# A change to a kernel

A Trainium2 kernel in Tile for eight cores. Each change is traced through the code before it is run; then its result is given, and at the end why.

## The inputs

From the reference program:

~~~python
kernel_name = 'mk_seq_preln_d1_jaxref_r4_826e3a'
_drawn_inputs = setup_float32
def setup_float32(seed: int=0):
    np.random.seed(seed)
    _w = jnp.asarray
    def _L0_attn_setup():
        import jax, jax.numpy as jnp
        import numpy as np
        import math
        B, N, E, D = (4, 2048, 256, 64)
        key = jax.random.key(0)
        kx, kq, kk, kv, ko = jax.random.split(key, 5)
        x = jax.random.normal(kx, (B, N, E), dtype=jnp.float32)
        wq = jnp.sign(jax.random.normal(kq, (D, E), dtype=jnp.float32)) / math.sqrt(E)
        wk = jnp.sign(jax.random.normal(kk, (D, E), dtype=jnp.float32)) / math.sqrt(E)
        wv = jnp.sign(jax.random.normal(kv, (D, E), dtype=jnp.float32)) / math.sqrt(E)
        wo = jnp.sign(jax.random.normal(ko, (E, D), dtype=jnp.float32)) / math.sqrt(D)
        return {'x': x, 'wq': wq, 'wk': wk, 'wv': wv, 'wo': wo}
    _L0_attn_in = _L0_attn_setup()
    def _L0_ffn_setup():
        import jax, jax.numpy as jnp
        import numpy as np
        import math
        BETA = 0.9
        THRESHOLD = 1.0
        NUM_STEPS = 5
        ALPHA = 2.0
        @jax.custom_vjp
        def spike_fn(u):
            return (u > 0).astype(u.dtype)
        def _spike_fwd(u):
            return (spike_fn(u), u)
        def _spike_bwd(u, g):
            s = jnp.pi / 2.0 * ALPHA * u
            return (g * (ALPHA / 2.0) / (1.0 + s * s),)
        spike_fn.defvjp(_spike_fwd, _spike_bwd)
        key = jax.random.key(0)
        k1, k2, k3 = jax.random.split(key, 3)
        n_embd = 256
        x = jax.random.normal(k1, (4, 512, n_embd), dtype=jnp.float32)
        W_fc = jax.random.normal(k2, (4 * n_embd, n_embd), dtype=jnp.float32) / math.sqrt(n_embd)
        W_proj = jax.random.normal(k3, (n_embd, 4 * n_embd), dtype=jnp.float32) / math.sqrt(4 * n_embd)
        return {'x': x, 'W_fc': W_fc, 'W_proj': W_proj}
    _L0_ffn_in = _L0_ffn_setup()
    _d = {'L0_attn_x': _L0_attn_in['x'], 'L0_attn_wq': _L0_attn_in['wq'], 'L0_attn_wk': _L0_attn_in['wk'], 'L0_attn_wv': _L0_attn_in['wv'], 'L0_attn_wo': _L0_attn_in['wo'], 'L0_ffn_W_fc': _L0_ffn_in['W_fc'], 'L0_ffn_W_proj': _L0_ffn_in['W_proj']}
    _x0 = _d['L0_attn_x']
    _d['L0_attn_x'] = jax.random.normal(jax.random.fold_in(jax.random.key(0), 1), (8, 1024, 256), dtype=_x0.dtype)
    del _x0
    return _d
def setup_float32(seed=0):
    import zlib
    import numpy as np
    out = dict(_drawn_inputs(seed))
    spreads = {}
    factors = {}
    for name, (base, spread) in spreads.items():
        noise = np.random.default_rng([zlib.crc32(name.encode()), seed]).standard_normal(out[name].shape)
        drawn = base * np.exp(spread * noise) if base else spread * noise
        out[name] = jnp.asarray(drawn.astype(out[name].dtype))
    for name, factor in factors.items():
        out[name] = (out[name] * factor).astype(out[name].dtype)
    return out
def setup_inputs():
    return {k: jnp.asarray(v).astype(jnp.bfloat16) for k, v in setup_float32(0).items()}
~~~

## The kernel

This version passes the check below.

~~~python
import math
from contextlib import ExitStack
import concourse.tile as tile
from concourse import mybir
from concourse.bass_types import dram_disjoint_views
from concourse.libnrt import logical_to_physical_core_id
from concourse.masks import make_identity
from concourse.replica_groups import PhysicalAddress, get_dma_mask_from_physical
BF = mybir.dt.bfloat16
F32 = mybir.dt.float32
ALU = mybir.AluOpType
ACT = mybir.ActivationFunctionType
AX = mybir.AxisListType
ENG = mybir.EngineType
N_TOK = 1024
E = 256
D = 64
F = 1024
NT = 8
NCH = 4
EPS = 1e-5
ROUNDS = [(j * E, E) for j in range(NT - 1)] + [(7 * E, 128), (7 * E + 128, 128)]
def spike_thresholds():
    s = sum(0.9**i for i in range(5))
    need = [1.0, 1.0 + 0.9, 1.0 + 0.81 + 1.0, 1.0 + 0.81 + 0.9 + 1.0, 1.0 + 0.729 + 0.81 + 0.9 + 1.0]
    return [v / s for v in need]
def input_shard_spec():
    return {"L0_attn_x": (("core_a", "core_b", "hbm"), None, None)}
def flat(ap):
    return ap.rearrange("p a b -> p (a b)")
def kernel(tc: tile.TileContext, ins: dict, outs: list) -> None:
    nc = tc.nc
    x, out = ins["L0_attn_x"], outs[0]
    xv = x[0].rearrange("(p j) e -> p j e", j=NT)
    views = dram_disjoint_views(out[:, :, :], len(ROUNDS))
    thr = spike_thresholds()
    with (
        tc.sbuf_pool(name="w", bufs=1) as wp,
        tc.sbuf_pool(name="work", bufs=2) as wk,
        tc.psum_pool(name="pu", bufs=2) as pu,
        tc.psum_pool(name="px", bufs=2) as px,
        tc.psum_pool(name="py", bufs=2) as py,
    ):
        recv = [wp.tile([128, 8, n], BF, name=f"recv{r}") for r, (_, n) in enumerate(ROUNDS)]
        x_sb = wp.tile([128, NT, E], BF, name="x")
        wkv_n = wp.tile([128, E], BF, name="wkv_n")
        wq_n = wp.tile([64, E], BF, name="wq_n")
        wo_n = wp.tile([128, 2, D], BF, name="wo_n")
        wfc_n = wp.tile([128, 8, E], BF, name="wfc_n")
        wpj_n = wp.tile([128, 2, F], BF, name="wpj_n")
        ident = wp.tile([128, 128], BF, name="ident")
        warm = wp.tile([128, 512], BF, name="warm")
        wkvT = wp.tile([128, 2, 129], BF, name="wkvT")
        wqT = wp.tile([128, 2, D], BF, name="wqT")
        woT = wp.tile([64, E], BF, name="woT")
        wom = wp.tile([64, 1], BF, name="wom")
        wkv_c = wp.tile([128, E], BF, name="wkv_c")
        wq_c = wp.tile([64, E], BF, name="wq_c")
        junk = wp.tile([128, E], BF, name="junk")
        sm = wp.tile([128, 4], F32, name="sm")
        one = wp.tile([128, 1], F32, name="one")
        xT = wp.tile([128, 2, N_TOK], BF, name="xT")
        ss1 = wp.tile([128, NT], F32, name="ss1")
        junk2 = wp.tile([128, E], BF, name="junk2")
        msq = wp.tile([128, NT], F32, name="msq")
        dev = wp.tile([128, NT], F32, name="dev")
        r2 = wp.tile([128, NT], F32, name="r2")
        r1 = wp.tile([128, NT], F32, name="r1")
        k_sb = wp.tile([128, NT, D], BF, name="k_sb")
        v_sb = wp.tile([128, NT, D], BF, name="v_sb")
        q_sb = wp.tile([128, NT, D + 1], BF, name="q_sb")
        qT = wp.tile([65, N_TOK], BF, name="qT")
        eT = wp.tile([64, D], BF, name="eT")
        u_raw = wp.tile([65, E], BF, name="u_raw")
        u_cen = wp.tile([65, E], BF, name="u_cen")
        u_mean = wp.tile([65, 1], BF, name="u_mean")
        negm2 = wp.tile([128, NT], F32, name="negm2")
        wfcT = wp.tile([128, 8, 2, 128], BF, name="wfcT")
        wpjT = wp.tile([128, 8, E], BF, name="wpjT")
        x1T = [wp.tile([128, 2, 256], BF, name=f"x1T{c}") for c in range(NCH)]
        x1f = [wp.tile([128, 2, E], BF, name=f"x1f{c}") for c in range(NCH)]
        ss2 = wp.tile([128, NT], F32, name="ss2")
        rr = wp.tile([128, NT], F32, name="rr")
        def bank(pool):
            return pool.tile([128, 1024 if pool is pu else 512], F32, name="bank_" + pool.name)
        with tc.manual_schedule(engines={ENG.PE, ENG.Activation, ENG.DVE, ENG.Pool}), ExitStack() as stack:
            nc.sync.dma_start(out=x_sb[:, 0:4, :], in_=xv[:, 0:4, :])
            nc.sync.dma_start(out=wkv_n[0:64, :], in_=ins["L0_attn_wk"][:, :])
            nc.sync.dma_start(out=wkv_n[64:128, :], in_=ins["L0_attn_wv"][:, :])
            nc.sync.dma_start(out=x_sb[:, 4:8, :], in_=xv[:, 4:8, :])
            nc.sync.dma_start(out=wq_n[:], in_=ins["L0_attn_wq"][:, :])
            nc.sync.dma_start(out=wo_n[:], in_=ins["L0_attn_wo"].rearrange("(c p) d -> p c d", p=128))
            nc.sync.dma_start(out=wfc_n[:], in_=ins["L0_ffn_W_fc"].rearrange("(j p) e -> p j e", p=128))
            nc.sync.dma_start(out=wpj_n[:], in_=ins["L0_ffn_W_proj"].rearrange("(c p) f -> p c f", p=128))
            make_identity(nc, ident[:])
            nc.vector.memset(warm[:], 0.0)
            nc.vector.memset(one[:], 1.0)
            nc.scalar.activation(sm[:, 3:4], one[:], ACT.Sqrt)
            nc.vector.memset(wkvT[:, :, 128:129], -1.0 / E)
            nc.vector.memset(u_raw[64:65, :], 0.0)
            nc.vector.memset(u_cen[64:65, :], 1.0)
            nc.vector.memset(u_mean[64:65, :], 1.0)
            collective = tc.collective(
                replica_groups=[list(range(8))], shared_outs=[t[:] for t in recv], sems=len(ROUNDS) + 1
            )
            cc = stack.enter_context(collective)
            def fill(ap, n):
                for _ in range(n):
                    nc.tensor.matmul(ap, warm[:, 0:128], warm[:], start=True, stop=True)
            xps = {}
            kv = {}
            def x_transpose(c):
                xps[c] = bank(px)
                if c == 0:
                    fill(xps[c][:], 5)
                ps = xps[c][:].bitcast(BF)
                for i in range(2):
                    for k in range(2):
                        o = (k * 2 + i) * 128
                        nc.tensor.transpose(ps[:, o : o + 128], x_sb[:, 2 * c + i, k * 128 : (k + 1) * 128], ident[:])
            def x_evac(c):
                s = slice(c * 256, (c + 1) * 256)
                src = xps[c][:].bitcast(BF)[:, 0:512].rearrange("p (k t) -> p k t", k=2)
                nc.vector.tensor_copy(xT[:, :, s], src)
            def x_square(j):
                if j in (6, 7):
                    nc.vector.tensor_tensor_reduce(
                        junk2[:], x_sb[:, j, :], x_sb[:, j, :], 1.0, 0.0, ALU.mult, ALU.add, ss1[:, j : j + 1]
                    )
                else:
                    nc.scalar.activation(junk[:], x_sb[:, j, :], ACT.Square, accum_out=ss1[:, j : j + 1])
            def project(c):
                h, o = c // 2, (c % 2) * 2
                if o == 0:
                    kv[h] = bank(pu)
                for i in range(2):
                    j = 2 * c + i
                    b = (o + i) * 256
                    for k in range(2):
                        nc.tensor.matmul(
                            kv[h][:, b : b + 129], xT[:, k, j * 128 : (j + 1) * 128], wkvT[:, k, :], start=(k == 0), stop=(k == 1)
                        )
            def half_view(h):
                return kv[h][:].rearrange("p (i n) -> p i n", i=4), slice(4 * h, 4 * h + 4)
            def half_stats(h):
                v, s = half_view(h)
                nc.scalar.activation(msq[:, s], v[:, :, 128], ACT.Square, scale=16.0)
                nc.vector.scalar_tensor_tensor(
                    dev[:, s], ss1[:, s], E * EPS, msq[:, s], op0=ALU.add, op1=ALU.subtract
                )
                nc.vector.reciprocal(r2[:, s], dev[:, s])
            def half_k(h):
                v, s = half_view(h)
                nc.scalar.copy(k_sb[:, s, :], v[:, :, 0:D])
                nc.scalar.copy(q_sb[:, s, D], v[:, :, 128])
            def half_v(h):
                v, s = half_view(h)
                nc.vector.tensor_tensor(
                    v_sb[:, s, :], v[:, :, D : 2 * D], r2[:, s].unsqueeze(2).to_broadcast([128, 4, D]), op=ALU.mult
                )
            def half_r(h):
                s = slice(4 * h, 4 * h + 4)
                nc.scalar.activation(r1[:, s], r2[:, s], ACT.Sqrt)
            wps = bank(py)
            wpb = wps[:].bitcast(BF)
            x_transpose(0)
            x_transpose(1)
            for j in range(4):
                x_square(j)
            nc.scalar.activation(junk[0:64, :], wq_n[:], ACT.Copy, accum_out=sm[0:64, 1:2])
            x_square(4)
            x_square(5)
            nc.gpsimd.tensor_scalar(wq_c[:], wq_n[:], float(E), sm[0:64, 1:2], op0=ALU.mult, op1=ALU.subtract)
            nc.vector.reduce_sum(sm[:, 0:1], wkv_n[:], axis=AX.X)
            x_evac(0)
            nc.vector.tensor_scalar(wkv_c[:], wkv_n[:], float(E), sm[:, 0:1], op0=ALU.mult, op1=ALU.subtract)
            x_evac(1)
            for k in range(2):
                nc.tensor.transpose(wpb[:, k * 128 : (k + 1) * 128], wkv_c[:, k * 128 : (k + 1) * 128], ident[:])
            x_square(6)
            nc.vector.tensor_copy(wkvT[:, :, 0:128], wpb[:, 0:256].rearrange("p (k n) -> p k n", k=2))
            x_square(7)
            x_transpose(2)
            project(0)
            x_transpose(3)
            x_evac(2)
            x_evac(3)
            project(1)
            half_stats(0)
            half_k(0)
            project(2)
            project(3)
            half_v(0)
            for k in range(2):
                nc.tensor.transpose(wpb[0:64, 512 + k * 128 : 512 + (k + 1) * 128], wo_n[:, k, :], ident[:])
            for k in range(2):
                nc.tensor.transpose(wpb[:, 256 + k * 64 : 256 + (k + 1) * 64], wq_c[:, k * 128 : (k + 1) * 128], ident[0:64, 0:64])
            half_stats(1)
            nc.vector.tensor_copy(flat(wqT[:]), wpb[:, 256:384])
            half_k(1)
            half_v(1)
            half_r(0)
            nc.scalar.activation(woT[:], wpb[0:64, 512:768], ACT.Copy, accum_out=sm[0:64, 2:3])
            nc.gpsimd.tensor_scalar(wom[:], sm[0:64, 2:3], -1.0 / E, None, op0=ALU.mult)
            wfps = bank(pu)[:].bitcast(BF)
            def wfc_transpose(f):
                for k in range(2):
                    o = (f * 2 + k) * 128
                    nc.tensor.transpose(wfps[:, o : o + 128], wfc_n[:, f, k * 128 : (k + 1) * 128], ident[:])
            def wfc_evac(f, n, copy):
                copy(wfcT[:, f : f + n].rearrange("p a b c -> p (a b c)"), wfps[:, f * 256 : (f + n) * 256])
            for f in range(4):
                wfc_transpose(f)
            wfc_evac(0, 2, nc.scalar.copy)
            half_r(1)
            qps = bank(px)
            for j in range(NT):
                for k in range(2):
                    nc.tensor.matmul(
                        qps[:, j * D : (j + 1) * D], xT[:, k, j * 128 : (j + 1) * 128], wqT[:, k, :], start=(k == 0), stop=(k == 1)
                    )
            eu = bank(px)
            for j in range(NT):
                nc.tensor.matmul(eu[0:64, 0:64], v_sb[:, j, :], k_sb[:, j, :], start=(j == 0), stop=(j == NT - 1))
            def q_scale(h):
                s = slice(4 * h, 4 * h + 4)
                nc.vector.tensor_tensor(
                    q_sb[:, s, 0:D],
                    qps[:, h * 256 : (h + 1) * 256].rearrange("p (i d) -> p i d", i=4),
                    r1[:, s].unsqueeze(2).to_broadcast([128, 4, D]),
                    op=ALU.mult,
                )
            qtp = [bank(py), None]
            def q_transpose(j):
                if j == 4:
                    qtp[1] = bank(py)
                ps = qtp[j // 4][:].bitcast(BF)
                o = (j % 4) * 128
                nc.tensor.transpose(ps[0:65, o : o + 128], q_sb[:, j, :], ident[:])
            def q_evac(j, n):
                ps = qtp[j // 4][:].bitcast(BF)
                o = (j % 4) * 128
                nc.scalar.copy(qT[:, j * 128 : (j + n) * 128], ps[0:65, o : o + n * 128])
            def wpj_transpose(g):
                ps = bank(py)[:].bitcast(BF)
                for i in range(4):
                    for k in range(2):
                        f = 4 * g + i
                        o = (i * 2 + k) * 128
                        nc.tensor.transpose(ps[:, o : o + 128], wpj_n[:, k, f * 128 : (f + 1) * 128], ident[:])
                return ps
            q_scale(0)
            for f in (4, 5):
                wfc_transpose(f)
            nc.scalar.activation(eT[:], eu[0:64, 0:64], ACT.Copy, scale=math.sqrt(3.0 / D) * 2.0**-12)
            q_scale(1)
            q_transpose(0)
            q_transpose(1)
            nc.tensor.matmul(eu[0:64, 64 : 64 + E], eT[:], woT[:], start=True, stop=True)
            nc.tensor.matmul(eu[0:64, 320:321], eT[:], wom[:], start=True, stop=True)
            q_evac(0, 2)
            nc.vector.tensor_scalar(u_cen[0:64, :], eu[0:64, 64 : 64 + E], eu[0:64, 320:321], None, op0=ALU.add)
            for f in (6, 7):
                wfc_transpose(f)
            for j in range(4, NT):
                q_transpose(j)
            wfc_evac(2, 2, nc.scalar.copy)
            nc.scalar.copy(u_raw[0:64, :], eu[0:64, 64 : 64 + E])
            nc.scalar.copy(u_mean[0:64, :], eu[0:64, 320:321])
            xa = {}
            us = {}
            hs = {}
            ys = {}
            yb = {}
            mk = {}
            def attn(c):
                a, b = bank(px), bank(px)
                for k in range(2):
                    nc.tensor.matmul(
                        a[:, k * 256 : (k + 1) * 256],
                        u_cen[:, k * 128 : (k + 1) * 128],
                        qT[:, c * 256 : (c + 1) * 256],
                        start=True,
                        stop=True,
                    )
                xa[c] = a, b
                for i in range(2):
                    j = 2 * c + i
                    nc.tensor.matmul(
                        b[:, i * 256 : (i + 1) * 256], qT[:, j * 128 : (j + 1) * 128], u_raw[:], start=True, stop=True
                    )
            def x1_transposed(c):
                a = xa[c][0]
                step = 1 if c == 0 else 2
                for k in range(0, 2, step):
                    nc.vector.tensor_tensor(
                        x1T[c][:, k : k + step, :],
                        a[:, k * 256 : (k + step) * 256].rearrange("p (k t) -> p k t", k=step),
                        xT[:, k : k + step, c * 256 : (c + 1) * 256],
                        op=ALU.add,
                    )
            ats = {}
            def attn_evac(c):
                ats[c] = wk.tile([128, 512], F32, name="at")
                nc.scalar.copy(ats[c][:], xa[c][1][:])
            def resid(j):
                c, i = j // 2, j % 2
                nc.gpsimd.tensor_tensor(x1f[c][:, i, :], ats[c][:, i * E : (i + 1) * E], x_sb[:, j, :], op=ALU.add)
            def stats2(j):
                c, i = j // 2, j % 2
                nc.scalar.activation(
                    junk[:], x1f[c][:, i, :], ACT.Square, bias=negm2[:, j : j + 1], accum_out=ss2[:, j : j + 1]
                )
            def rr2(c):
                s = slice(2 * c, 2 * c + 2)
                nc.vector.tensor_scalar(rr[:, s], ss2[:, s], 1.0 / E, EPS, op0=ALU.mult, op1=ALU.add)
                nc.vector.reciprocal(rr[:, s], rr[:, s])
            def ffn1(c, g, pieces=1):
                if g == 0:
                    hs[c] = wk.tile([128, 8, 256], BF, name="hs")
                u = bank(pu)
                def mm(k, i):
                    nc.tensor.matmul(
                        u[:, i * 256 : (i + 1) * 256],
                        wfcT[:, 4 * g + i, k, :],
                        x1T[c][:, k, :],
                        start=(k == 0 and i % 2 == 0),
                        stop=(k == 1 and i % 2 == 1),
                    )
                if c == 0 and g == 0:
                    for k in range(2):
                        for i in range(4):
                            mm(k, i)
                else:
                    for h in range(2):
                        for k in range(2):
                            for i in range(2):
                                mm(k, 2 * h + i)
                ru = wk.tile([128, 1024], BF, name="ru")
                w = 1024 // pieces
                for p in range(pieces):
                    nc.scalar.activation(ru[:, p * w : (p + 1) * w], u[:, p * w : (p + 1) * w], ACT.Relu)
                return ru
            def square(c, g, ru, pieces=1):
                h = flat(hs[c][:, 4 * g : 4 * g + 4, :])
                w = 1024 // pieces
                for p in range(pieces):
                    s = slice(p * w, (p + 1) * w)
                    nc.vector.tensor_tensor(h[:, s], ru[:, s], ru[:, s], op=ALU.mult)
            def ffn2(c, i, c0=0, n=E):
                y = bank(py)
                for f in range(8):
                    nc.tensor.matmul(
                        y[:, 0:n], hs[c][:, f, i * 128 : (i + 1) * 128], wpjT[:, f, c0 : c0 + n], start=(f == 0), stop=(f == 7)
                    )
                if i == 0:
                    yb[c] = wk.tile([128, 2, E], BF, name="yb")
                j = 2 * c + i
                nc.scalar.activation(yb[c][:, i, c0 : c0 + n], y[:, 0:n], ACT.Copy, scale=rr[:, j : j + 1])
            def masks(j, c0=0, n=E):
                m = [wk.tile([128, n], BF, name=f"m{k}_{n}") for k in range(5)]
                for k in range(5):
                    nc.vector.tensor_scalar(
                        m[k][:], yb[j // 2][:, j % 2, c0 : c0 + n], thr[k], 0.2, op0=ALU.is_gt, op1=ALU.mult
                    )
                return m
            def count(j):
                m = masks(j)
                nc.gpsimd.tensor_tensor(m[0][:], m[0][:], x1f[j // 2][:, j % 2, :], op=ALU.add)
                nc.gpsimd.tensor_tensor(m[0][:], m[0][:], m[1][:], op=ALU.add)
                nc.vector.tensor_tensor(m[2][:], m[2][:], m[3][:], op=ALU.add)
                return m
            def count2(m):
                nc.vector.tensor_tensor(m[2][:], m[2][:], m[4][:], op=ALU.add)
            def count3(j, m):
                nc.vector.tensor_tensor(recv[j][:, 0, :], m[0][:], m[2][:], op=ALU.add)
            def sum_pe(r, j, m, c0=0, n=E):
                acc = bank(px)
                for k in range(6):
                    src = x1f[j // 2][:, j % 2, c0 : c0 + n] if k == 0 else m[k - 1][:]
                    nc.tensor.matmul(acc[:, 0:n], ident[:], src, start=(k == 0), stop=(k == 5))
                nc.scalar.copy(recv[r][:, 0, :], acc[:, 0:n])
            def send(r):
                c0, n = ROUNDS[r]
                of = views[r].rearrange("r (p j) e -> p r (j e)", j=NT)
                for arm in tc.SwitchCoreId([ENG.Pool, ENG.SP]):
                    rank = arm.logical % 8
                    base = arm.logical - rank
                    me = arm.pa.phys
                    node = arm.node_id_4
                    dst = logical_to_physical_core_id(base, node)
                    if rank:
                        pa = PhysicalAddress.from_phys(dst, node_id=node)
                        mask = get_dma_mask_from_physical(me, dst)
                        cc.remote_dma(
                            recv[r][:, rank, :],
                            recv[r][:, 0, :],
                            remote_sem=cc.sems[r],
                            pid=pa.pnc,
                            routing_id=pa.rid,
                            dma_engine_mask=mask,
                            local_sem=cc.sems[len(ROUNDS)],
                        )
                        if r == len(ROUNDS) - 1:
                            cc.wait_inc(
                                cc.sems[len(ROUNDS)],
                                len(ROUNDS) * mask.bit_count(),
                                acquire_for_writing=[t[:, 0, :] for t in recv],
                                block_collective=True,
                            )
                    else:
                        if r == 0:
                            cc.wait_entry_barrier(synchronizes=[t[:] for t in recv])
                        num = sum(
                            get_dma_mask_from_physical(logical_to_physical_core_id(base + s, node), me).bit_count()
                            for s in range(1, 8)
                        )
                        nc.sync.dma_start(out=of[:, 0, c0 : c0 + n], in_=recv[r][:, 0, :])
                        cc.wait_inc(cc.sems[r], num, acquire=[recv[r][:, 1:8, :]])
                        nc.sync.dma_start(out=of[:, 1:8, c0 : c0 + n], in_=recv[r][:, 1:8, :])
            def mean2():
                mp = bank(py)
                for j in range(NT):
                    nc.tensor.matmul(mp[:, j : j + 1], qT[:, j * 128 : (j + 1) * 128], u_mean[:], start=True, stop=True)
                nc.vector.tensor_copy(negm2[:], mp[:, 0:NT])
            attn(0)
            x1_transposed(0)
            for j in (2, 3):
                q_transpose(j)
            q_evac(2, 2)
            q_evac(4, 4)
            wfc_evac(4, 4, nc.vector.tensor_copy)
            attn_evac(0)
            resid(0)
            ru = ffn1(0, 0)
            resid(1)
            attn(1)
            x1_transposed(1)
            square(0, 0, ru)
            wps = wpj_transpose(0)
            nc.vector.tensor_copy(flat(wpjT[:, 0:4]), wps[:])
            attn_evac(1)
            ru = ffn1(0, 1)
            mean2()
            wps = wpj_transpose(1)
            nc.vector.tensor_copy(flat(wpjT[:, 4:8]), wps[:])
            square(0, 1, ru)
            stats2(0)
            resid(2)
            stats2(1)
            rr2(0)
            resid(3)
            for c in (1, 2):
                for g in range(2):
                    j = 2 * c - 3 + g
                    if j >= 0:
                        m = count(j)
                    ru = ffn1(c, g)
                    if g == 0:
                        attn(c + 1)
                        x1_transposed(c + 1)
                    stats2(2 * c + g)
                    if g == 1:
                        rr2(c)
                        attn_evac(c + 1)
                    if j >= 0:
                        count2(m)
                    square(c, g, ru)
                    if c == 2 and g == 0:
                        resid(5)
                    if g == 1:
                        resid(2 * c + 2)
                    if j >= 0:
                        count3(j, m)
                        send(j)
                    ffn2(c - 1, g)
            resid(7)
            m = count(3)
            ru = ffn1(3, 0)
            stats2(6)
            stats2(7)
            count2(m)
            square(3, 0, ru)
            count3(3, m)
            send(3)
            ffn2(2, 0)
            ru = ffn1(3, 1, pieces=2)
            m = count(4)
            square(3, 1, ru, pieces=2)
            count2(m)
            rr2(3)
            count3(4, m)
            send(4)
            ffn2(2, 1)
            m = count(5)
            ffn2(3, 0)
            count2(m)
            m6 = masks(6)
            count3(5, m)
            send(5)
            ffn2(3, 1, 0, 128)
            m7 = masks(7, 0, 128)
            ffn2(3, 1, 128, 128)
            sum_pe(6, 6, m6)
            send(6)
            sum_pe(7, 7, m7, 0, 128)
            send(7)
            m7 = masks(7, 128, 128)
            sum_pe(8, 7, m7, 128, 128)
            send(8)
~~~

## The check

Each version is built for the chip and then run in the instruction-level simulator with its race detector on. The run must end, and the outputs must be finite and agree with the reference within bounds. A version can fail by a data race, a semaphore race, a deadlock, NaN or inf, wrong values, a read of memory that it has not written, or a refusal by the build. The simulator fills memory that was never written with NaN and refuses most reads of bytes that still belong to an earlier tile. Tile gives a tile its slot at its first write; tiles of one tag take their slots in the order in which the code first writes them, while other ready work may be reordered; a deadlock over slots is found when the kernel is built.

## Change 1, to the kernel above

~~~diff
--- before.py
+++ after.py
@@ -19,7 +19,7 @@
 NT = 8
 NCH = 4
 EPS = 1e-5
-ROUNDS = [(j * E, E) for j in range(NT - 1)] + [(7 * E, 128), (7 * E + 128, 128)]
+ROUNDS = [(j * E, E) for j in range(NT)]
 def spike_thresholds():
     s = sum(0.9**i for i in range(5))
     need = [1.0, 1.0 + 0.9, 1.0 + 0.81 + 1.0, 1.0 + 0.81 + 0.9 + 1.0, 1.0 + 0.729 + 0.81 + 0.9 + 1.0]
@@ -74,6 +74,7 @@
         u_raw = wp.tile([65, E], BF, name="u_raw")
         u_cen = wp.tile([65, E], BF, name="u_cen")
         u_mean = wp.tile([65, 1], BF, name="u_mean")
+        um = wp.tile([64, 1], F32, name="um")
         negm2 = wp.tile([128, NT], F32, name="negm2")
         wfcT = wp.tile([128, 8, 2, 128], BF, name="wfcT")
         wpjT = wp.tile([128, 8, E], BF, name="wpjT")
@@ -85,9 +86,9 @@
             return pool.tile([128, 1024 if pool is pu else 512], F32, name="bank_" + pool.name)
         with tc.manual_schedule(engines={ENG.PE, ENG.Activation, ENG.DVE, ENG.Pool}), ExitStack() as stack:
             nc.sync.dma_start(out=x_sb[:, 0:4, :], in_=xv[:, 0:4, :])
-            nc.sync.dma_start(out=wkv_n[0:64, :], in_=ins["L0_attn_wk"][:, :])
-            nc.sync.dma_start(out=wkv_n[64:128, :], in_=ins["L0_attn_wv"][:, :])
+            nc.scalar.dma_start(out=wkv_n[0:64, :], in_=ins["L0_attn_wk"][:, :])
             nc.sync.dma_start(out=x_sb[:, 4:8, :], in_=xv[:, 4:8, :])
+            nc.scalar.dma_start(out=wkv_n[64:128, :], in_=ins["L0_attn_wv"][:, :])
             nc.sync.dma_start(out=wq_n[:], in_=ins["L0_attn_wq"][:, :])
             nc.sync.dma_start(out=wo_n[:], in_=ins["L0_attn_wo"].rearrange("(c p) d -> p c d", p=128))
             nc.sync.dma_start(out=wfc_n[:], in_=ins["L0_ffn_W_fc"].rearrange("(j p) e -> p j e", p=128))
@@ -123,7 +124,7 @@
                 src = xps[c][:].bitcast(BF)[:, 0:512].rearrange("p (k t) -> p k t", k=2)
                 nc.vector.tensor_copy(xT[:, :, s], src)
             def x_square(j):
-                if j in (6, 7):
+                if j in (3, 6, 7):
                     nc.vector.tensor_tensor_reduce(
                         junk2[:], x_sb[:, j, :], x_sb[:, j, :], 1.0, 0.0, ALU.mult, ALU.add, ss1[:, j : j + 1]
                     )
@@ -165,27 +166,26 @@
             wpb = wps[:].bitcast(BF)
             x_transpose(0)
             x_transpose(1)
-            for j in range(4):
+            x_square(3)
+            for j in (0, 1, 2, 4, 5):
                 x_square(j)
-            nc.scalar.activation(junk[0:64, :], wq_n[:], ACT.Copy, accum_out=sm[0:64, 1:2])
-            x_square(4)
-            x_square(5)
-            nc.gpsimd.tensor_scalar(wq_c[:], wq_n[:], float(E), sm[0:64, 1:2], op0=ALU.mult, op1=ALU.subtract)
-            nc.vector.reduce_sum(sm[:, 0:1], wkv_n[:], axis=AX.X)
             x_evac(0)
+            x_evac(1)
+            nc.vector.tensor_scalar(junk2[:], wkv_n[:], 1.0, 0.0, op0=ALU.mult, op1=ALU.add, accum_out=sm[:, 0:1])
+            x_transpose(2)
+            x_square(6)
             nc.vector.tensor_scalar(wkv_c[:], wkv_n[:], float(E), sm[:, 0:1], op0=ALU.mult, op1=ALU.subtract)
-            x_evac(1)
+            x_square(7)
             for k in range(2):
                 nc.tensor.transpose(wpb[:, k * 128 : (k + 1) * 128], wkv_c[:, k * 128 : (k + 1) * 128], ident[:])
-            x_square(6)
-            nc.vector.tensor_copy(wkvT[:, :, 0:128], wpb[:, 0:256].rearrange("p (k n) -> p k n", k=2))
-            x_square(7)
-            x_transpose(2)
-            project(0)
             x_transpose(3)
             x_evac(2)
+            nc.scalar.activation(junk[0:64, :], wq_n[:], ACT.Copy, accum_out=sm[0:64, 1:2])
+            nc.gpsimd.tensor_scalar(wq_c[:], wq_n[:], float(E), sm[0:64, 1:2], op0=ALU.mult, op1=ALU.subtract)
+            nc.vector.tensor_copy(wkvT[:, :, 0:128], wpb[:, 0:256].rearrange("p (k n) -> p k n", k=2))
+            project(0)
+            project(1)
             x_evac(3)
-            project(1)
             half_stats(0)
             half_k(0)
             project(2)
@@ -200,19 +200,21 @@
             half_k(1)
             half_v(1)
             half_r(0)
-            nc.scalar.activation(woT[:], wpb[0:64, 512:768], ACT.Copy, accum_out=sm[0:64, 2:3])
-            nc.gpsimd.tensor_scalar(wom[:], sm[0:64, 2:3], -1.0 / E, None, op0=ALU.mult)
+            half_r(1)
             wfps = bank(pu)[:].bitcast(BF)
+            wpps = bank(pu)[:].bitcast(BF)
             def wfc_transpose(f):
                 for k in range(2):
                     o = (f * 2 + k) * 128
                     nc.tensor.transpose(wfps[:, o : o + 128], wfc_n[:, f, k * 128 : (k + 1) * 128], ident[:])
             def wfc_evac(f, n, copy):
                 copy(wfcT[:, f : f + n].rearrange("p a b c -> p (a b c)"), wfps[:, f * 256 : (f + n) * 256])
-            for f in range(4):
-                wfc_transpose(f)
-            wfc_evac(0, 2, nc.scalar.copy)
-            half_r(1)
+            def wpj_transpose(f):
+                for k in range(2):
+                    o = (f * 2 + k) * 128
+                    nc.tensor.transpose(wpps[:, o : o + 128], wpj_n[:, k, f * 128 : (f + 1) * 128], ident[:])
+            def wpj_evac(f, n, copy):
+                copy(flat(wpjT[:, f : f + n]), wpps[:, f * 256 : (f + n) * 256])
             qps = bank(px)
             for j in range(NT):
                 for k in range(2):
@@ -241,32 +243,31 @@
                 ps = qtp[j // 4][:].bitcast(BF)
                 o = (j % 4) * 128
                 nc.scalar.copy(qT[:, j * 128 : (j + n) * 128], ps[0:65, o : o + n * 128])
-            def wpj_transpose(g):
-                ps = bank(py)[:].bitcast(BF)
-                for i in range(4):
-                    for k in range(2):
-                        f = 4 * g + i
-                        o = (i * 2 + k) * 128
-                        nc.tensor.transpose(ps[:, o : o + 128], wpj_n[:, k, f * 128 : (f + 1) * 128], ident[:])
-                return ps
+            nc.scalar.activation(woT[:], wpb[0:64, 512:768], ACT.Copy, accum_out=sm[0:64, 2:3])
+            nc.gpsimd.tensor_scalar(wom[:], sm[0:64, 2:3], -1.0 / E, None, op0=ALU.mult)
+            for f in range(4):
+                wfc_transpose(f)
             q_scale(0)
-            for f in (4, 5):
-                wfc_transpose(f)
             nc.scalar.activation(eT[:], eu[0:64, 0:64], ACT.Copy, scale=math.sqrt(3.0 / D) * 2.0**-12)
-            q_scale(1)
-            q_transpose(0)
-            q_transpose(1)
             nc.tensor.matmul(eu[0:64, 64 : 64 + E], eT[:], woT[:], start=True, stop=True)
             nc.tensor.matmul(eu[0:64, 320:321], eT[:], wom[:], start=True, stop=True)
+            for j in range(4):
+                q_transpose(j)
+            wfc_evac(0, 2, nc.scalar.copy)
+            q_scale(1)
+            nc.vector.tensor_scalar(u_cen[0:64, 0:128], eu[0:64, 64:192], eu[0:64, 320:321], None, op0=ALU.add)
             q_evac(0, 2)
-            nc.vector.tensor_scalar(u_cen[0:64, :], eu[0:64, 64 : 64 + E], eu[0:64, 320:321], None, op0=ALU.add)
-            for f in (6, 7):
+            nc.scalar.copy(um[0:64, :], eu[0:64, 320:321])
+            nc.scalar.activation(u_cen[0:64, 128:256], eu[0:64, 192:320], ACT.Identity, bias=um[0:64, :])
+            for f in range(4, 8):
                 wfc_transpose(f)
             for j in range(4, NT):
                 q_transpose(j)
-            wfc_evac(2, 2, nc.scalar.copy)
+            wfc_evac(2, 2, nc.vector.tensor_copy)
             nc.scalar.copy(u_raw[0:64, :], eu[0:64, 64 : 64 + E])
             nc.scalar.copy(u_mean[0:64, :], eu[0:64, 320:321])
+            for f in range(4):
+                wpj_transpose(f)
             xa = {}
             us = {}
             hs = {}
@@ -303,9 +304,8 @@
             def attn_evac(c):
                 ats[c] = wk.tile([128, 512], F32, name="at")
                 nc.scalar.copy(ats[c][:], xa[c][1][:])
-            def resid(j):
-                c, i = j // 2, j % 2
-                nc.gpsimd.tensor_tensor(x1f[c][:, i, :], ats[c][:, i * E : (i + 1) * E], x_sb[:, j, :], op=ALU.add)
+            def resid(c):
+                nc.gpsimd.tensor_tensor(flat(x1f[c][:]), ats[c][:], flat(x_sb[:, 2 * c : 2 * c + 2, :]), op=ALU.add)
             def stats2(j):
                 c, i = j // 2, j % 2
                 nc.scalar.activation(
@@ -347,22 +347,25 @@
                 for p in range(pieces):
                     s = slice(p * w, (p + 1) * w)
                     nc.vector.tensor_tensor(h[:, s], ru[:, s], ru[:, s], op=ALU.mult)
-            def ffn2(c, i, c0=0, n=E):
-                y = bank(py)
-                for f in range(8):
+            def ffn2_part(c, i, f0, f1):
+                if f0 == 0:
+                    ys[c, i] = bank(py)
+                for f in range(f0, f1):
                     nc.tensor.matmul(
-                        y[:, 0:n], hs[c][:, f, i * 128 : (i + 1) * 128], wpjT[:, f, c0 : c0 + n], start=(f == 0), stop=(f == 7)
-                    )
+                        ys[c, i][:, 0:E], hs[c][:, f, i * 128 : (i + 1) * 128], wpjT[:, f, :], start=(f == 0), stop=(f == 7)
+                    )
+            def y_evac(c, i):
                 if i == 0:
                     yb[c] = wk.tile([128, 2, E], BF, name="yb")
                 j = 2 * c + i
-                nc.scalar.activation(yb[c][:, i, c0 : c0 + n], y[:, 0:n], ACT.Copy, scale=rr[:, j : j + 1])
-            def masks(j, c0=0, n=E):
-                m = [wk.tile([128, n], BF, name=f"m{k}_{n}") for k in range(5)]
+                nc.scalar.activation(yb[c][:, i, :], ys[c, i][:, 0:E], ACT.Copy, scale=rr[:, j : j + 1])
+            def ffn2(c, i):
+                ffn2_part(c, i, 0, 8)
+                y_evac(c, i)
+            def masks(j):
+                m = [wk.tile([128, E], BF, name=f"m{k}") for k in range(5)]
                 for k in range(5):
-                    nc.vector.tensor_scalar(
-                        m[k][:], yb[j // 2][:, j % 2, c0 : c0 + n], thr[k], 0.2, op0=ALU.is_gt, op1=ALU.mult
-                    )
+                    nc.vector.tensor_scalar(m[k][:], yb[j // 2][:, j % 2, :], thr[k], 0.2, op0=ALU.is_gt, op1=ALU.mult)
                 return m
             def count(j):
                 m = masks(j)
@@ -374,12 +377,12 @@
                 nc.vector.tensor_tensor(m[2][:], m[2][:], m[4][:], op=ALU.add)
             def count3(j, m):
                 nc.vector.tensor_tensor(recv[j][:, 0, :], m[0][:], m[2][:], op=ALU.add)
-            def sum_pe(r, j, m, c0=0, n=E):
+            def sum_pe(j, m):
                 acc = bank(px)
                 for k in range(6):
-                    src = x1f[j // 2][:, j % 2, c0 : c0 + n] if k == 0 else m[k - 1][:]
-                    nc.tensor.matmul(acc[:, 0:n], ident[:], src, start=(k == 0), stop=(k == 5))
-                nc.scalar.copy(recv[r][:, 0, :], acc[:, 0:n])
+                    src = x1f[j // 2][:, j % 2, :] if k == 0 else m[k - 1][:]
+                    nc.tensor.matmul(acc[:, 0:E], ident[:], src, start=(k == 0), stop=(k == 5))
+                nc.scalar.copy(recv[j][:, 0, :], acc[:, 0:E])
             def send(r):
                 c0, n = ROUNDS[r]
                 of = views[r].rearrange("r (p j) e -> p r (j e)", j=NT)
@@ -425,31 +428,27 @@
                 nc.vector.tensor_copy(negm2[:], mp[:, 0:NT])
             attn(0)
             x1_transposed(0)
-            for j in (2, 3):
-                q_transpose(j)
+            for f in range(4, 8):
+                wpj_transpose(f)
             q_evac(2, 2)
+            wfc_evac(4, 4, nc.vector.tensor_copy)
             q_evac(4, 4)
-            wfc_evac(4, 4, nc.vector.tensor_copy)
+            ru = ffn1(0, 0)
+            wpj_evac(0, 4, nc.vector.tensor_copy)
+            attn(1)
+            wpj_evac(4, 4, nc.vector.tensor_copy)
             attn_evac(0)
             resid(0)
-            ru = ffn1(0, 0)
-            resid(1)
-            attn(1)
             x1_transposed(1)
             square(0, 0, ru)
-            wps = wpj_transpose(0)
-            nc.vector.tensor_copy(flat(wpjT[:, 0:4]), wps[:])
-            attn_evac(1)
             ru = ffn1(0, 1)
             mean2()
-            wps = wpj_transpose(1)
-            nc.vector.tensor_copy(flat(wpjT[:, 4:8]), wps[:])
+            attn_evac(1)
+            resid(1)
             square(0, 1, ru)
             stats2(0)
-            resid(2)
             stats2(1)
             rr2(0)
-            resid(3)
             for c in (1, 2):
                 for g in range(2):
                     j = 2 * c - 3 + g
@@ -462,49 +461,47 @@
                     stats2(2 * c + g)
                     if g == 1:
                         rr2(c)
+                    else:
                         attn_evac(c + 1)
                     if j >= 0:
                         count2(m)
                     square(c, g, ru)
-                    if c == 2 and g == 0:
-                        resid(5)
-                    if g == 1:
-                        resid(2 * c + 2)
+                    if g == 0:
+                        resid(c + 1)
                     if j >= 0:
                         count3(j, m)
                         send(j)
                     ffn2(c - 1, g)
-            resid(7)
             m = count(3)
             ru = ffn1(3, 0)
             stats2(6)
             stats2(7)
             count2(m)
             square(3, 0, ru)
+            rr2(3)
+            ffn2(2, 0)
             count3(3, m)
             send(3)
-            ffn2(2, 0)
+            ffn2(2, 1)
+            m = count(4)
             ru = ffn1(3, 1, pieces=2)
-            m = count(4)
+            count2(m)
             square(3, 1, ru, pieces=2)
-            count2(m)
-            rr2(3)
             count3(4, m)
             send(4)
-            ffn2(2, 1)
             m = count(5)
-            ffn2(3, 0)
             count2(m)
-            m6 = masks(6)
+            ffn2_part(3, 0, 0, 4)
+            ffn2_part(3, 1, 0, 4)
+            ffn2_part(3, 0, 4, 8)
+            y_evac(3, 0)
+            ffn2_part(3, 1, 4, 8)
+            y_evac(3, 1)
             count3(5, m)
             send(5)
-            ffn2(3, 1, 0, 128)
-            m7 = masks(7, 0, 128)
-            ffn2(3, 1, 128, 128)
-            sum_pe(6, 6, m6)
+            m6 = masks(6)
+            m7 = masks(7)
+            sum_pe(6, m6)
             send(6)
-            sum_pe(7, 7, m7, 0, 128)
+            sum_pe(7, m7)
             send(7)
-            m7 = masks(7, 128, 128)
-            sum_pe(8, 7, m7, 128, 128)
-            send(8)
~~~

### Trace

1. The hunks, in order.
- `ROUNDS` goes from nine entries to eight. It sizes `recv`, `views` and the semaphores.
- `um` is a new [64,1] F32 tile.
- The two wkv loads move to the ACT queue.
- `x_square(3)` moves to DVE. The opening is reordered, and `reduce_sum` becomes a `tensor_scalar` with `accum_out`.
- `half_r(1)` and the woT/wom pair move, and `wpps` takes a `pu` tile.
- `u_cen` is written in two halves, by DVE and by ACT.
- `resid` handles a whole chunk.
- `ffn2` splits into part and evacuation, and the mask tags are renamed.
- The main part is reordered, and the tail ends at `send(7)`.

2. Rounds. Entries are (0,256), (256,256) ... (1792,256). `views` has 8 parts, `recv` 8 tiles, and the collective 9 semaphores, with index 8 the local one. The calls are `send(0)` at c=1,g=1, `send(1)` and `send(2)` at c=2, then 3 to 7. The final local wait tests `r == len(ROUNDS) - 1`, i.e. r=7, for 8 × mask bits, and eight remote DMAs raise it. Each `cc.sems[r]` has one increment set and one wait. Columns 0..2047 are covered once. The counts agree.

3. Early loads and statistics. `wkv_n[0:64]` and `[64:128]` are still both written before any read under the same name, and a semaphore orders the DMA. The new sum writes `junk2` (128×256, the right shape) and `sm[:, 0:1]` in F32: w·1.0, reduced with add. Is the result still the row sum? The factor 1.0 and the constant 0.0 leave it unchanged, the weights are ±1/16, and the accumulator is fp32, so yes. `x_square(6)` and `x_square(7)` overwrite `junk2` on the same engine, and nobody reads it. `ss1` column 3 is written before `half_stats(0)`.

4. `px` in the opening. The tiles are xps0, xps1, xps2, xps3, qps, eu. `x_transpose(2)` takes xps0's slot after `x_evac(0)`, and `x_transpose(3)` takes xps1's after `x_evac(1)`. `project(0)` follows the copy into `wkvT`. `project(1)` now precedes `x_evac(3)`, but reads tokens 256..511, written by `x_evac(1)`. `project(3)` comes after `x_evac(3)`. `wq_c` is made before its transposes.

5. `pu`: 4 KiB tiles, two slots, in order kv0, kv1, wfps, wpps, then u(0,0), u(0,1). wfps waits for `half_v(0)` and the `half_k(0)` reads, wpps for those of half 1. Each is fully traced before. wpps columns reach (7·2+1)·128+128 = 2048 bf16 = 4096 bytes, which fits. u(0,0) needs wfps free: its readers are `wfc_evac(0,2)`, `(2,2)` and `(4,4)`, all independent of u(0,0). u(0,1) needs `wpj_evac(0,4)` and `(4,4)`, both ahead on DVE, whose transposes stand on PE before `ffn1(0, 0)`. No cycle.

6. `py`: wps, qtp0, qtp1, mp, then ys. `q_transpose(4)` takes the wps slot. The last wps reader is the woT activation, moved later but still ahead, and it reads only what the earlier wo_n transposes wrote. mp takes qtp0's slot after `q_evac(0,2)` and `q_evac(2,2)`. Columns 2 and 3 of qtp0 are now transposed before either evacuation. `q_transpose(0..3)` reads `q_scale(0)` and the `half_k(0)` column, and 4..7 follow `q_scale(1)`, whose `r1` comes from the earlier `half_r(1)`.

7. `eu` and `u_cen`. The matmuls into columns 64..320 follow `eT`, `woT` and `wom`, all written. `start=True` in a bank where eT's source group was complete clears only bits, not data (the Trainium skill, PSUM page). DVE reads 64:192 and pointer 320 while ACT copies `um` and reads 192:320. Can these collide in the one bank? All are accesses of one tile, and the dependency tracker serializes two engines on the same bank. `um` is F32, written on all 64 rows before the Identity activation reads it as bias. Halves 0:128 and 128:256 cover all columns, and row 64 has its memset.

8. `attn(1)` now stands before `attn_evac(0)`. Its `a` needs the old `a`, read by `x1_transposed(0)`. Its `b` needs the old `b`, whose reader `attn_evac(0)` comes later in the text. Is that a slot deadlock? ACT order is u_raw, u_mean, `q_evac(2,2)`, `q_evac(4,4)`, the relu of `ffn1(0, 0)`, `attn_evac(0)`. The relu needs matmuls that PE issues before `attn(1)`, which need `x1T0` and wfcT from DVE work already ahead. Nothing ACT needs lies behind `attn(1)` on PE, and the `at` slot is free. PE merely stalls there. The release depends on all accessors, so the late read is counted.

9. Chunk order after that. `attn_evac(1)` precedes `attn(2)`; at c=1,g=0 `attn_evac(2)` waits for `resid(0)` over its `at` slot, and `attn_evac(3)` for `resid(1)`; both precede. `resid(c)` flattens [128,2,256] to 512 on `x1f` and `x_sb`, matching the [128, 512] `at` tile, all in SBUF, legal for GpSimd. `stats2(2)` and `stats2(3)` read x1f1 from `resid(1)`, `stats2(4)` x1f2 from `resid(2)` at c=1, `stats2(6)` x1f3 from `resid(3)` at c=2. `negm2` comes from `mean2` before `stats2(0)`.

10. Tail. `ffn2(2, 0)` and `ffn2(2, 1)` precede `count(4)` and `count(5)`, which read yb2. `rr2(3)` follows `stats2(7)`. ys(3,0) and ys(3,1) use both `py` banks with interleaved groups. Do their start flags disturb each other? They lie in separate banks and a clear covers only its own bank. Parts 0..3 read `square(3, 0)`, parts 4..7 `square(3, 1)`. yb3 takes yb1's slot after masks(3). Mask tags go 3,4,5,6,7 over two slots: masks(6) needs masks(4), finished by `count3(4)`; masks(7) needs masks(5), finished by `count3(5)` before it. m6 and m7 then coexist in two slots. `sum_pe` takes `px` after `attn_evac(3)` and sums 0.2 masks with x1f as before.

11. Weighing. No write is missing, no index leaves its tile, and every slot wait points at work that can run. The riskiest new access is the first write of `attn(1)`'s `b` ahead of the `attn_evac(0)` text. It is closed by `nc.scalar.copy(ats[c][:], xa[c][1][:])` depending only on PE work issued earlier. Second is the `accum_out` sum, which is neutral by its constants. The forecast is a pass.

Verdict before the run: it passes the check (chance of passing: 80 in 100).

### Result

The version passed the check.

## Why change 1 passed

A near version read memory that it had not written, or went out of bounds:

~~~text
concourse.bass_interp.WorkerFailure: Worker process crashed during simulation: 1 (exit code 1), 2 (exit code 1), 3 (exit code 1), 4 (exit code 1), 5 (exit code 1), 6 (exit code 1), 7 (exit code 1), 8 (exit code 1)
Worker 1 raised RuntimeError: Attempt to read data for sbuf tensor ss1_135 (id: 32) accessed memory that's partially uninitialized
(The other workers' errors are in this exception's `raised`, and on stderr.)
~~~

From that version to this one:

~~~diff
--- before.py
+++ after.py
@@ -125,5 +125,5 @@
                 nc.vector.tensor_copy(xT[:, :, s], src)
             def x_square(j):
-                if j in (6, 7):
+                if j in (3, 6, 7):
                     nc.vector.tensor_tensor_reduce(
                         junk2[:], x_sb[:, j, :], x_sb[:, j, :], 1.0, 0.0, ALU.mult, ALU.add, ss1[:, j : j + 1]
@@ -167,6 +167,6 @@
             x_transpose(0)
             x_transpose(1)
-            x_square(7)
-            for j in range(4):
+            x_square(3)
+            for j in (0, 1, 2, 4, 5):
                 x_square(j)
             x_evac(0)
@@ -176,5 +176,5 @@
             x_square(6)
             nc.vector.tensor_scalar(wkv_c[:], wkv_n[:], float(E), sm[:, 0:1], op0=ALU.mult, op1=ALU.subtract)
-            x_square(5)
+            x_square(7)
             for k in range(2):
                 nc.tensor.transpose(wpb[:, k * 128 : (k + 1) * 128], wkv_c[:, k * 128 : (k + 1) * 128], ident[:])
~~~

The easiest place to break was the reordered set of `x_square` calls. Each call writes one column of `ss1`, and `half_stats(1)` reads `ss1[:, s]` with `s = slice(4, 8)` in one DVE instruction. No memset covers `ss1`, so all eight columns need a call.

This version calls `x_square(3)`, then `for j in (0, 1, 2, 4, 5):`, then `x_square(6)` and `x_square(7)`. That is 3, 0, 1, 2, 4, 5, 6, 7: eight distinct columns, all before `half_stats(0)`. The test `if j in (3, 6, 7):` only chooses the engine. Both branches write `ss1[:, j : j + 1]`.

The near version calls `x_square(7)`, `for j in range(4):`, `x_square(6)` and `x_square(5)`. That is seven columns, and column 4 has no writer. Its message names `ss1_135` as "partially uninitialized". The reader is not named, but it is likely the `scalar_tensor_tensor` of `half_stats(1)`, the only kind of instruction that reads columns 4 to 7. The line `for j in (0, 1, 2, 4, 5):` supplies the missing column.

The rule that every byte of `ss1` that `half_stats(1)` reads must have been written comes from the stated check and the message.

The trace in hindsight. The forecast was right, but the step that should have decided it is thin. Step 3 says "`ss1` column 3 is written before `half_stats(0)`" and mentions 6 and 7, without listing 4 and 5. Step 11's "No write is missing" is true, yet for `ss1` no printed count supports it.

Step 8 is false in "need `x1T0` and wfcT from DVE work already ahead". For `ffn1(0, 0)`, `wfcT` 0 and 1 come from ACT through `wfc_evac(0, 2, nc.scalar.copy)`, and only 2 and 3 come from DVE. That copy precedes the relu on ACT, so the no-deadlock finding stands.

The check settles the doubts over `attn(1)` before `attn_evac(0)` and the mask slots when the kernel is built, and the one over the `eu` bank in the simulator. The chip was not run.

To carry over. When per-column calls are reordered or moved between engines, list the index of every call and check that the set covers each column slice read later, here `ss1` 0 to 3 and 4 to 7.
